# A change to a kernel

A Trainium2 kernel in raw Bass. Each change is traced through the code before it is run; then its result is given, and at the end why.

## The inputs

From the reference program:

~~~python
kernel_name = 'mk_rec_standalone_d1_rec_r8_527e33'
~~~

The reference program's inputs, by name, type and shape:

~~~text
r_uid: int32 [512]
r_mid: int32 [512]
r_cat: int32 [512]
r_historical_mid: int32 [512, 200]
r_historical_cat: int32 [512, 200]
r_mask: int32 [512, 200]
L0_rec_user_table: float32 [12500, 64]
L0_rec_mat_table: float32 [125000, 64]
L0_rec_cat_table: float32 [1000, 64]
L0_rec_lau_w1: float32 [512, 256]
L0_rec_lau_b1: float32 [256]
L0_rec_lau_w2: float32 [256, 128]
L0_rec_lau_b2: float32 [128]
L0_rec_lau_w3: float32 [128, 1]
L0_rec_lau_b3: float32 [1]
L0_rec_bn0_g: float32 [448]
L0_rec_bn0_b: float32 [448]
L0_rec_mlp_w1: float32 [448, 512]
L0_rec_mlp_b1: float32 [512]
L0_rec_bn1_g: float32 [512]
L0_rec_bn1_b: float32 [512]
L0_rec_mlp_w2: float32 [512, 256]
L0_rec_mlp_b2: float32 [256]
L0_rec_bn2_g: float32 [256]
L0_rec_bn2_b: float32 [256]
L0_rec_mlp_w3: float32 [256, 2]
L0_rec_mlp_b3: float32 [2]
~~~

## The kernel

This version passes the check below. Parts that the changes do not touch are left out, as marked.

~~~python
from collections import namedtuple
from contextlib import ExitStack
import concourse.bass as bass
from concourse import mybir
F32 = mybir.dt.float32
I32 = mybir.dt.int32
BF16 = mybir.dt.bfloat16
F16 = mybir.dt.float16
ALU = mybir.AluOpType
ACT = mybir.ActivationFunctionType
AX = mybir.AxisListType
P = 128
B, T, E = 512, 200, 64
D = 2 * E
C = B // P
H1, H2 = 256, 128
M1 = H1 // P
G = 4
S = B // (4 * G)
HALVES = 2
SLOTS = HALVES * P
W = 32
RINGS = 4
BODY = 16
LOADS = 2
LAG = 6
F1, F2, NOUT = 512, 256, 2
GROUPS = (slice(0, 1), slice(1, C))
SPAN = (8, 24)
SINCE = (0, 8)
# ... lines 31 to 34 left out
NEVER = -2.0 ** 56
# ... lines 36 to 41 left out
SORTED = Plan(units=S, halves=1, tiles=(range(0, 4), range(4, 7), range(7, 10), range(10, 13)),
              by_product=(2, 2, 2, 2), late=(1, 1, 2, 2), windows=firsts(WIDTHS), peel=S, ring=4, pairs=2)
GENERAL = Plan(units=2 * S, halves=2, tiles=tuple(range(4 * a, 4 * a + 4) for a in range(4)),
               by_product=(1, 2, 2, 2), late=None, windows=firsts([[P] * G] * 4), peel=4, ring=2, pairs=1)
MOST = max(SORTED.by_product)
MADE = max(sum(plan.by_product) for plan in (SORTED, GENERAL))
TILES = 16
POS = TILES * W
for plan in (SORTED, GENERAL):
# ... lines 51 to 53 left out
class At:
    def __init__(self, plan, base, j):
        self.plan, self.base, self.j = plan, base, j
# ... lines 57 to 60 left out
        self.turn = base * (BODY // 4 // plan.ring) + unit // plan.ring
        self.load_turn = base * (BODY // 4 // LOADS) + unit // LOADS
        self.half = unit % plan.halves
        self.column = base * (BODY // 4 // plan.halves) + unit // plan.halves
# ... lines 65 to 70 left out
    def made(self):
# ... lines 72 to 82 left out
def rec_kernel(nc, r_uid, r_mid, r_cat, r_historical_mid, r_historical_cat, r_mask, user_table,
# ... lines 84 to 92 left out
    with ctx:
# ... lines 94 to 98 left out
        def sem(name):
            return ctx.enter_context(nc.semaphore(name))
        ident = sb("ident", [P, P])
        ones_t = sb("ones_t", [P, T])
        ones = ones_t[:, 0:P]
        w1_raw = sb("w1_raw", [P, 4, H1])
        w_cur = sb("w_cur", [P, H1])
# ... lines 106 to 128 left out
        stack = sb("stack", [P, W])
        class_of = sb("class_of", [P, 3, G, W + 8])
# ... lines 131 to 150 left out
        rank = sb("rank", [P, C])
        reached = sb("reached", [P, C, 16])
        row_class = sb("row_class", [P, C])
        row_turn = sb("row_turn", [P, C])
        in_turn = sb("in_turn", [P, C, S])
        perm = sb("perm", [P, C, B])
# ... lines 157 to 159 left out
        perm_t = sb("perm_t", [P, 4, B], BF16)
        turned = sb("turned", [P, 2, 2, TILES * W + W])
        cat_small = sb("cat_small", [P, 2, W * MADE], F16)
# ... lines 163 to 165 left out
        user_tok = sb("user_tok", [P, C, E])
        cur_t = sb("cur_t", [P, B])
        user_t = sb("user_t", [P, B])
# ... lines 169 to 178 left out
        neg_scores = sb("neg_scores", [P, POS])
        neg_max = sb("neg_max", [P, 1])
        exps = sb("exps", [P, POS])
# ... lines 182 to 188 left out
        rank_of = spent_t1[:, 0:2 * B].rearrange("p (k b) -> p k b", k=2)
        key_diag = spent_t1[:, 2 * B:3 * B].rearrange("p (c q) -> p c q", c=C)
        in_class = spent_t1[:, 3 * B:4 * B].rearrange("p (c q) -> p c q", c=C)
        apart = weights
        signs = mask_term
        w_base = exps[:, 0:H1]
# ... lines 195 to 217 left out
        bn_scale = sb("bn_scale", [P, 10])
        half_out, result, result_rest = [spent_w[:, k * 4 * NOUT:(k + 1) * 4 * NOUT].rearrange(
# ... lines 220 to 226 stand in the diff
        ps_z2 = bank("ps_z2")
        ps_soft = bank("ps_soft")
        ps_pool = bank("ps_pool")
        ps_out = (ps_pool, ps_soft)
        ps_order = ps_base
        pool_rows = ps_pool[:, 0:D]
# ... lines 233 to 236 left out
        loaded_lau = sem("loaded_lau")
# ... lines 238 to 240 left out
        tables_ready = sem("tables_ready")
# ... lines 242 to 244 left out
        user_gathered = sem("user_gathered")
        vec = sem("vec")
        edges_turned = sem("edges_turned")
        edges_ready = sem("edges_ready")
        counts_ready = sem("counts_ready")
        sort_key_ready = sem("sort_key_ready")
        diag_ready = sem("diag_ready")
        keys_spread = sem("keys_spread")
# ... lines 253 to 260 stand in the diff
        excess_ready = sem("excess_ready")
        most_flipped = sem("most_flipped")
# ... lines 263 to 267 left out
        cat_stored = sem("cat_stored")
        parts_ready = sem("parts_ready")
        params_ready = sem("params_ready")
        halved = sem("halved")
        sums_done = sem("sums_done")
        biases_ready = sem("biases_ready")
# ... lines 274 to 278 left out
        base_ready = sem("base_ready")
        user_flipped = sem("user_flipped")
        user_ready = sem("user_ready")
        perm_turned = sem("perm_turned")
        perm_taken = sem("perm_taken")
        idx_copied = sem("idx_copied")
        gathered = [[sem(f"gathered{r}_{a}") for a in range(4)] for r in range(RINGS)]
        cats_loaded = [sem(f"cats_loaded{k}") for k in range(LOADS)]
# ... lines 287 to 321 left out
        order_ready = sem("order_ready")
        stored = sem("stored")
# ... lines 324 to 330 stand in the diff
        def hist_pair(plan):
            size = plan.pairs * G * W * plan.tiles[3].stop
            return hist_t_all[:, 0:size].rearrange("p (k g w) -> p k g w", k=plan.pairs, g=G)
        def walk(eng, plan, tick, then=None):
# ... lines 335 to 346 left out
        def wait(eng, semaphore, count):
            if not isinstance(count, int) or count > 0:
                eng.wait_ge(semaphore, count)
        def counting(eng, semaphore):
            count = 0
            def chain(ins, more=False):
                nonlocal count
                count += 1
                ins.then_inc(semaphore, 1)
                if not more:
                    eng.wait_ge(semaphore, count)
            return chain
        def spread_loop(sp, plan):
            made = W * sum(plan.by_product)
            def load(t):
                wait(sp, one_hot_ready, 4 * (t.n - LOADS + 1))
                if plan.halves == 1:
# ... lines 364 to 375 stand in the diff
                store(1)
            for n in range(min(plan.peel, plan.units)):
                load(At(plan, 0, 4 * n))
                if plan.halves == 1 and n == SINCE[1] - 2:
# ... lines 380 to 385 left out
        def _(sp):
            for k, src in enumerate((r_uid, r_mid, r_cat)):
                sp.dma_start(own_raw[:, k, :], src.rearrange("(p c) -> p c", c=C)).then_inc(loaded_own, 16)
            for k, src in enumerate((r_historical_mid, r_historical_cat)):
                sp.dma_start(tok_raw[:, k, :, :], src.rearrange("(p c) t -> p c t", c=C)).then_inc(loaded_tok, 16)
            sp.dma_start(w1_raw[:, :, :], lau_w1.rearrange("(k p) n -> p k n", p=P)).then_inc(loaded_lau, 16)
            sp.dma_start(b1_col[:, :], lau_b1.rearrange("(m p) -> p m", p=P)).then_inc(loaded_lau, 16)
            sp.dma_start(w2_sb[:, :, :], lau_w2.rearrange("(k p) n -> p k n", p=P)).then_inc(loaded_lau, 16)
            sp.dma_start(b2_col[:, :], lau_b2.rearrange("(p a) -> p a", a=1)).then_inc(loaded_lau, 16)
            sp.dma_start(w3_sb[:, :], lau_w3).then_inc(loaded_lau, 16)
            sp.dma_start(b3_all[:, :],
                         lau_b3.rearrange("(a n) -> a n", a=1).broadcast_to([P, 1])).then_inc(loaded_lau, 16)
            for k, src in enumerate((bn0_g, bn0_b)):
                sp.dma_start(bn0[0:E, k, 0:1], src[0:E].rearrange("(p a) -> p a", a=1)).then_inc(loaded_mlp, 16)
                sp.dma_start(bn0[:, k, 1:4], src[E:].rearrange("(c p) -> p c", p=P)).then_inc(loaded_mlp, 16)
            sp.dma_start(cat_f, cat_table.rearrange("(k p) e -> p k e", p=KP)).then_inc(loaded_cat, 16)
            for k, (g1, g2) in enumerate(((bn1_g, bn2_g), (bn1_b, bn2_b))):
                sp.dma_start(bn1[:, k, :], g1.rearrange("(c p) -> p c", p=P)).then_inc(loaded_mlp, 16)
                sp.dma_start(bn2[:, k, :], g2.rearrange("(c p) -> p c", p=P)).then_inc(loaded_mlp, 16)
            sp.dma_start(mw1[0:E, 0, :], mlp_w1[0:E, :]).then_inc(loaded_mlp, 16)
            sp.dma_start(mw1[:, 1:4, :], mlp_w1[E:, :].rearrange("(c p) n -> p c n", p=P)).then_inc(loaded_mlp, 16)
            sp.dma_start(mb1[:, :], mlp_b1.rearrange("(m p) -> p m", p=P)).then_inc(loaded_mlp, 16)
            sp.dma_start(mw2[:, :, :], mlp_w2.rearrange("(k p) n -> p k n", p=P)).then_inc(loaded_mlp, 16)
            sp.dma_start(mb2[:, :], mlp_b2.rearrange("(m p) -> p m", p=P)).then_inc(loaded_mlp, 16)
            sp.dma_start(mw3[:, :, :], mlp_w3.rearrange("(k p) n -> p k n", p=P)).then_inc(loaded_mlp, 16)
            sp.dma_start(mb3[:, :],
                         mlp_b3.rearrange("(a n) -> a n", a=1).broadcast_to([P, NOUT])).then_inc(loaded_mlp, 16)
            sp.wait_ge(most_ready, 1)
# ... lines 414 to 417 left out
            sp.wait_ge(order_ready, 1)
            sp.dma_start(out.rearrange("(p c) n -> p (c n)", c=C),
                         in_order[:, :, :].rearrange("p c n -> p (c n)")).then_inc(stored, 16)
            sp.wait_ge(stored, 16)
        def gather(pool, dst, table, idx, done):
            pool.indirect_dma_start(dst, None, table[:, :],
                                    bass.IndirectOffsetOnAxis(idx, axis=0)).then_inc(done, 16)
# ... lines 425 to 448 left out
        def _(pool):
            pool.memset(ident[:, :], 0.0).then_inc(consts_ready, 1)
# ... lines 451 to 467 left out
            pool.memset(edges[:, 4, :, 4:], 1.0).then_inc(tables_ready, 1)
            pool.memset(class_of[:, :, :, :], -1.0).then_inc(tables_ready, 1)
# ... lines 470 to 477 left out
            pool.wait_ge(tables_ready, 2)
# ... lines 479 to 491 left out
            last.then_inc(tables_ready, 1)
            pool.wait_ge(own_idx_ready, 3)
            for c in range(C):
                gather(pool, own_tok[:, c, 0:E], mat_table, own_idx[:, 1, c:c + 1], own_gathered)
                gather(pool, own_tok[:, c, E:D], cat_table, own_idx[:, 2, c:c + 1], own_gathered)
            for c in range(C):
# ... lines 498 to 506 stand in the diff
            with pool.Else():
                gather_loop(pool, SORTED)
        def mlp1(pe, m, chunks):
            for k in chunks:
                size = CHUNKS[k][1]
                last = pe.matmul(ps_z1[m // 2][m % 2][:, :], mw1[0:size, k, m * P:(m + 1) * P],
                                 x0[0:size, k, :], start=(k == 0), stop=(k == 3))
            return last
        def hold(pe, bank, count):
            for _ in range(count):
                pe.matmul(bank[:, :], perm_t[:, 0, 0:P], perm_t[:, 0, :], start=True, stop=True)
        def spread(pe, bank_of, kind, rows, window_of):
            for a in range(4):
                for g in range(G):
                    first, width, column = window_of(a, g)
# ... lines 522 to 530 left out
        def tensor_loop(pe, plan):
# ... lines 532 to 534 left out
            def tick(t):
# ... lines 536 to 574 left out
                if z.a == 0 and z.within:
                    wait(pe, pooled_taken, z.n)
                    if isinstance(z.n, int) and z.n == 0:
                        pe.wait_ge(user_ready, 1)
# ... lines 579 to 594 left out
                if z.a == 0 and z.within:
                    wait(pe, rows_ready, z.n + 1)
                    pe.matmul(pool_cols, pooled_rows[:, :], stack[:, :], start=True, stop=True).then_inc(rows_flipped, 1)
# ... lines 598 to 612 left out
                    pe.wait_ge(slots_turned, 4)
                    mlp1(pe, 0, (0,))
                if isinstance(t.q, int) and t.q == quarters + LAG - 1:
# ... lines 616 to 621 stand in the diff
                if plan.halves == 1 and t == SPREAD[0]:
                    pe.wait_ge(slots_turned, 3)
                    pe.wait_ge(small_ready, 2)
                    spread(pe, ps_slots, 0, GROUPS[1], sorted_window)
            walk(pe, plan, tick, then)
# ... lines 627 to 648 stand in the diff
            pe.wait_ge(tables_ready, 1)
            for k in range(5):
                last = pe.matmul(ps_hist[:, k:k + 1], edges[:, k, :, :].rearrange("a g x -> a (g x)")[:, 0:P],
                                 ones[0:1, 0:1], start=True, stop=True)
            last.then_inc(edges_turned, 1)
            pe.wait_ge(diag_ready, C)
            pe.matmul(ps_soft[:, :], ones[:, :], key_diag[:, :, :].rearrange("p c q -> p (c q)"),
                      start=True, stop=True).then_inc(keys_spread, 1)
            pe.wait_ge(loaded_lau, 96)
            pe.wait_ge(halved, 4)
# ... lines 659 to 678 stand in the diff
                pe.wait_ge(tok_ready, 2)
                pe.wait_ge(setup_done, M1)
                for h in range(2):
# ... lines 682 to 688 stand in the diff
                                         key_diag[:, c, :], in_turn[:, c, :], start=(c == 0), stop=(c == C - 1))
                last.then_inc(counted, 1)
                pe.wait_ge(levels_ready, 1)
                pe.wait_ge(biases_ready, 3)
                pe.wait_ge(slots_turned, 4)
                pe.wait_ge(small_ready, 2)
                pe.wait_ge(levels_ready, 2)
# ... lines 696 to 704 stand in the diff
                flip_own(pe)
                pe.wait_ge(levels_ready, 1)
                pe.wait_ge(biases_ready, 3)
# ... lines 708 to 742 left out
        def std(act, first, count, turn):
            cols = slice(first, first + count)
            act.wait_ge(var_ready, turn)
            act.activation(bn_std[:, cols], bn_mv[:, cols, 1], ACT.Sqrt, bias=eps_col[:, :]).then_inc(std_ready, 1)
        def take_own(act):
            act.wait_ge(own_flipped, 1)
            act.activation(cur_t[:, :], ps_hist[:, :], ACT.Copy).then_inc(cur_ready, 1)
            for m in range(M1):
                act.wait_ge(shared_done, 1 + m)
# ... lines 752 to 760 stand in the diff
                last = act.activation(cat_small[:, turn, made], bank[:, stop - (made.stop - made.start):stop], ACT.Copy)
            last.then_inc(small_ready, 1)
        def scalar_loop(act, plan):
            per_unit = plan.tiles[3].stop
            hist_t = hist_pair(plan)
            def copy_idx(t):
                wait(act, pooled, t.n - plan.ring + 1)
                if plan.halves == 1:
                    turn = 1 if not isinstance(t.n, int) or t.n >= SINCE[1] else 0
                else:
                    turn = t.half
                act.activation(idx_ring[:, t.slot, :, 0:per_unit],
                               turned[:, :, turn, bass.ds(t.column, per_unit, W)],
                               ACT.Copy).then_inc(idx_copied, 1)
            def tick(t):
# ... lines 776 to 778 left out
                if z.within:
                    wait(act, z2_done, z.q - 1)
                    for m in range(M1):
# ... lines 782 to 785 left out
                        for g in range(G):
                            width = plan.windows[z.a][g][1]
                            last = act.activation(t1[:, z.two, m, at:at + width], ps_z1[0][m][:, at:at + width],
                                                  ACT.Tanh, scale=0.5,
                                                  bias=z1_bias[:, m, bass.ds(z.row(g), 1)])
# ... lines 791 to 793 left out
                if z.within:
# ... lines 795 to 797 left out
                    act.activation(hist_t[:, z.pair, :, W * tiles.start:W * tiles.stop].rearrange(
                        "p g (u c) -> p u g c", c=W),
                        ps_hist[:, 0:P * len(tiles)].rearrange("p (u g c) -> p u g c", g=G, c=W),
                        ACT.Copy).then_inc(hist_taken, 1)
                z = t.ago(3)
                if z.within:
# ... lines 804 to 806 left out
                    act.activation(t2[:, z.two, 0:total], ps_z2[:, 0:total], ACT.Tanh, bias=z2_bias[:, :],
                                   scale=0.25).then_inc(t2_ready, 1)
                z = t.ago(7)
                if z.a == 0 and z.within:
                    wait(act, neg_scores_ready, z.n + 1)
                    wait(act, weights_ready, z.n)
                    act.activation(exps[:, 0:per_unit * W], neg_scores[:, 0:per_unit * W], ACT.Exp, scale=-1.0,
                                   bias=neg_max[:, :], accum_out=exp_sum[:, :]).then_inc(exps_ready, 1)
                z = t.ago(8)
                if z.a == 0 and z.within:
                    wait(act, pooled, z.n + 1)
                    wait(act, rows_flipped, z.n)
                    act.activation(pooled_rows[:, :], pool_rows, ACT.Copy).then_inc(rows_ready, 1)
# ... lines 820 to 834 left out
            if plan.halves == 1:
                take_own(act)
            if plan.halves == 2:
                act.wait_ge(counted, 2)
                act.activation(count_level[:, :].rearrange("p (s h) -> p h s", h=2),
# ... lines 840 to 845 stand in the diff
                if plan.halves == 1 and t == SPREAD[0] + 1:
                    act.wait_ge(slots_turned, 4)
            walk(act, plan, tick, then)
        @block.scalar
        def _(act):
            act.dma_start(tok_raw[:, 2, :, :], r_mask.rearrange("(p c) t -> p c t", c=C)).then_inc(loaded_mask, 16)
            act.wait_ge(edges_turned, 1)
            act.activation(edge_col[:, :], ps_hist[:, 0:5], ACT.Copy).then_inc(edges_ready, 1)
# ... lines 854 to 859 left out
            for c in range(C):
                act.activation(key_diag[:, c, :], ident[:, :], ACT.Copy, scale=sort_key[:, c:c + 1])                   .then_inc(diag_ready, 1)
            act.wait_ge(keys_spread, 1)
            for c in range(C):
                others = ps_soft[:, 0:P] if c == 0 else ps_soft[:, P:B]
                if c > 0:
# ... lines 866 to 871 stand in the diff
            act.activation(b2_half[:, :], b2_col[:, :], ACT.Copy, scale=0.5).then_inc(halved, 1)
            act.wait_ge(halved, 3)
            act.activation(w3_half, ones[:, :], ACT.Copy, scale=w3_col[:, :]).then_inc(halved, 1)
            act.wait_ge(cleared, 2)
            act.activation(w3_alt[:, :, 0], ones[:, 0:W // 2], ACT.Copy, scale=w3_col[:, :]).then_inc(biases_ready, 1)
            act.wait_ge(sums_done, 1)
            act.activation(z2_bias[:, :], ps_z2[:, 0:1], ACT.Identity, scale=0.25,
                           bias=b2_half[:, :]).then_inc(biases_ready, 1)
# ... lines 880 to 899 stand in the diff
                scalar_loop(act, GENERAL)
            with act.Else():
                scalar_loop(act, SORTED)
            def scaled(k, y, bank):
                act.wait_ge(scale_ready, k + 1)
                act.activation(y, bank[:, :], ACT.Identity, scale=bn_scale[:, 4 + k:5 + k],
                               bias=bn_off[:, 4 + k:5 + k]).then_inc(normed, 1)
# ... lines 907 to 913 left out
        def moments(dve, chain, first, sources, done=None, turn=0):
            for k, x in enumerate(sources):
                if done is not None:
                    dve.wait_ge(done, turn + k + 1)
# ... lines 918 to 922 left out
        def gains(dve, chain, first, count, affine, own, bias=None):
# ... lines 924 to 944 left out
        def pooled_moments(dve, chain, part):
            turns = (slice(0, S - 1), slice(S - 1, S))[part]
            for k in range(2):
                columns = pooled_t[:, k, :].rearrange("p (r s) -> p r s", s=S)[:, :, turns]
                chain(dve.bn_stats(bn_pooled[:, k, 6 * part:6 * part + 6], columns), k == 0 or part == 0)
        def norm_inputs(dve, chain, first, sources):
            gains(dve, chain, first, 2, bn0, first)
            for k, x in enumerate(sources, first):
# ... lines 953 to 967 stand in the diff
        def start_group(dve, chain, tok_group):
            group = GROUPS[tok_group]
            for k in range(2):
                chain(dve.tensor_tensor(tok_int[:, k, group, :], tok_int[:, k, group, :],
                                        tok_wrap[:, k, group, :], ALU.add), True)
# ... lines 973 to 976 left out
        def shift_group(dve, chain, tok_group, bit, halves=range(2)):
            group = GROUPS[tok_group]
            at = (slice(None), group)
            by, old, new = 1 << bit, bit % 2, 1 - bit % 2
            if 0 in halves:
                chain(dve.tensor_scalar(moving[at], shift[:, old, group, :], by, None, ALU.bitwise_and))
                chain(dve.copy_predicated(key[:, group, 0:T - by], moving[:, group, by:T], key[:, group, by:T]),
                      bit < BITS - 1)
            if 1 in halves and bit < BITS - 1:
                chain(dve.scalar_tensor_tensor(out=shift[:, new, group, :], in0=moving[at], scalar=0,
                                               in1=shift[:, old, group, :], op0=ALU.is_equal, op1=ALU.mult))
                chain(dve.copy_predicated(shift[:, new, group, 0:T - by], moving[:, group, by:T],
                                          shift[:, old, group, by:T]))
        def end_group(dve, chain, tok_group):
            group = GROUPS[tok_group]
            chain(dve.tensor_single_scalar(part[:, 0, group, :], key[:, group, :], CAT_BITS,
                                           ALU.logical_shift_right), True)
            chain(dve.tensor_single_scalar(part[:, 1, group, :], key[:, group, :], (1 << CAT_BITS) - 1,
                                           ALU.bitwise_and))
            for k in range(2):
                last = dve.tensor_copy(tok[:, k, group, 0:T], part[:, k, group, :])
            last.then_inc(tok_ready, 1)
# ... lines 999 to 1007 stand in the diff
                dve.wait_ge(small_ready, turn + 1)
            dve.transpose(turned[:, kind, turn, 0:width], bank[:, 0:width]).then_inc(slots_turned, 1)
        def vector_loop(dve, plan):
            units = plan.units
            width = W * plan.tiles[3].stop
            hist = hist_ring(plan)
            own_chain = counting(dve, own_steps)
            def tick(t):
                z = t.ago(1)
                if z.within:
# ... lines 1018 to 1020 left out
                    dve.tensor_reduce(hist[:, z.slot, last - count:last, E:D],
                                      ps_hist[:, 0:count * 3 * E].rearrange("p (u a e) -> p u e a", a=3, e=E),
                                      AX.X, ALU.add).then_inc(cats_taken, 1)
                z = t.ago(8)
                if z.a == 0 and z.within:
                    wait(dve, exps_ready, z.n + 1)
                    wait(dve, pooled, z.n)
                    dve.tensor_scalar(safe_sum[:, :], exp_sum[:, :], edge_col[:, 2 + plan.halves:3 + plan.halves], None,
                                      ALU.add).then_inc(safe_sum_ready, 1)
# ... lines 1030 to 1034 left out
                    dve.tensor_scalar(exps[:, 0:width], exps[:, 0:width], inv_sum[:, :], None,
                                      ALU.mult).then_inc(exps_scaled, 1)
                    wait(dve, exps_scaled, z.n + 1)
                    dve.nop(nofuse=True)
                    dve.transpose(weights[:, 0:width], exps[:, 0:width]).then_inc(weights_ready, 1)
                if t.within:
                    count = t.products()
                    wait(dve, cats_done, t.q - 1)
                    wait(dve, cats_loaded[t.load], 16 * (t.load_turn + 1))
# ... lines 1044 to 1049 left out
                if isinstance(t.q, int) and t.q == 4:
                    dve.wait_ge(user_ready, 1)
# ... lines 1052 to 1059 left out
                if z.a == 0 and z.within:
                    dve.tensor_scalar(mask_term[:, 0:width], slot_level[:, 0:width],
                                      count_level[:, bass.ds(z.n, 1)], score_bias[:, :],
                                      ALU.add, ALU.min).then_inc(mask_term_ready, 1)
# ... lines 1064 to 1072 left out
                if z.within:
                    wait(dve, z1_done, M1 * (z.q - 1))
                    if isinstance(z.q, int) and z.q == 0:
                        dve.wait_ge(base_ready, 1)
# ... lines 1077 to 1082 left out
                if z.a == 0 and z.within:
                    wait(dve, rows_flipped, z.n + 1)
                    rows = 4 // plan.halves
                    to = pooled_t[:, :, :].rearrange("p k (a g s) -> p k a g s", a=4, g=G)
                    to = to[:, :, rows * z.half:rows * (z.half + 1), :, bass.ds(z.column, 1)]
                    for kind in range(2):
                        last = dve.tensor_copy(to[:, kind, :, :, :].rearrange("p a g s -> p a (g s)"),
                                               pool_cols.rearrange("p (g a k) -> p k a g", g=G, k=2)[:, kind, 0:rows, :])
                    last.then_inc(pooled_taken, 1)
            group_chain = counting(dve, group_steps)
            def then(t):
                if t == 0:
# ... lines 1095 to 1109 stand in the diff
                        shift_group(dve, group_chain, 1, half // 2, (half % 2,))
                if t == PACK:
                    end_group(dve, group_chain, 1)
                for kind in (1, 0):
                    if t == SPREAD[kind] + 1:
# ... lines 1115 to 1121 stand in the diff
                end_group(dve, group_chain, 1)
                dve.wait_ge(counted, 1)
                dve.wait_ge(keys_spread, 1)
                for h, to in enumerate((in_class, key_diag)):
# ... lines 1126 to 1128 left out
                    last.then_inc(members_ready, 1)
# ... lines 1130 to 1132 left out
                dve.wait_ge(levels_ready, 2)
            else:
                for kind in (1, 0):
                    turn_slots(dve, 0, kind, ps_z1[0][kind], width)
            dve.wait_ge(loaded_cat, 16)
            own_chain(dve.tensor_copy(cat_part[:, :, 0, :], cat_f))
            own_chain(dve.tensor_tensor(cat_rest[:, 0, :, :], cat_f, cat_part[:, :, 0, :], ALU.subtract))
            own_chain(dve.tensor_copy(cat_part[:, :, 1, :], cat_rest[:, 0, :, :]))
# ... lines 1141 to 1146 stand in the diff
            walk(dve, plan, tick, then)
            dve.wait_ge(pooled_taken, units)
            if plan.halves == 2:
# ... lines 1150 to 1152 left out
        def _(dve):
# ... lines 1154 to 1157 left out
            dve.memset(rank_of[:, :, :], -1.0).then_inc(cleared, 1)
            dve.memset(w3_alt[:, :, :], 0.0).then_inc(cleared, 1)
            dve.wait_ge(loaded_own, 48)
            for k, size in enumerate((NU, NM, NC)):
                chain(dve.tensor_scalar(own_wrap[:, k, :], own_raw[:, k, :], 0, size, ALU.is_lt, ALU.mult), k < 2)
            chain(dve.tensor_tensor(own_sum[:, :, :], own_wrap[:, :, :], own_raw[:, :, :], ALU.add))
            for k, size in enumerate((NU, NM, NC)):
                dve.tensor_scalar(own_idx[:, k, :], own_sum[:, k, :], 0, size - 1,
                                  ALU.max, ALU.min).then_inc(own_idx_ready, 1)
# ... lines 1167 to 1173 stand in the diff
            start_group(dve, chain, 0)
            for bit in range(2):
                shift_group(dve, chain, 0, bit)
            dve.wait_ge(ahead_ready, C)
            dve.wait_ge(tables_ready, 3)
            for k, group in enumerate(GROUPS):
                rows = P * (group.stop - group.start)
                dve.tensor_scalar(rank[:, group], ahead[:, group], -0.5, (rows - 1) / 2,
                                  ALU.mult, ALU.add).then_inc(rank_ready, 1)
# ... lines 1183 to 1217 stand in the diff
                vector_loop(dve, SORTED)
            for k in range(2):
# ... lines 1220 to 1252 left out
            dve.tensor_tensor(parts[2], result_rest[:, :, :], parts[1], ALU.subtract).then_inc(result_ready, 1)
            dve.wait_ge(ordered, 1)
            dve.tensor_reduce(in_order[:, :, :], ps_order[:, 0:C * 3 * NOUT].rearrange(
                "p (c x n) -> p c n x", c=C, x=3), AX.X, ALU.add).then_inc(order_ready, 1)
# ... lines 1257 to 1273 left out
~~~

## The check

Each version is built for the chip and then run in the instruction-level simulator with its race detector on. The run must end, and the outputs must be finite and agree with the reference within bounds. A version can fail by a data race, a semaphore race, a deadlock, NaN or inf, wrong values, a read of memory that it has not written, or a refusal by the build. The simulator fills memory that was never written with NaN and refuses most reads of bytes that still belong to an earlier tile. The race detector takes semaphore waits and drains, with what follows from them, as order. Queue order serves between TensorE's matmuls and transposes, except in the row-tile case below; on another engine it does not order a compute instruction's write after an earlier compute instruction's read, whatever the distance. It also counts as data races, when nothing orders them, two engines on one PSUM bank and 32-partition quadrant, reads included; two matmuls from different row tiles of one tiling mode into one bank and quadrant; and two Pool instructions in which different Q7 cores both read or both write the same 16 partitions, the cores being counted from each operand's start partition. A wait on an engine's compute instruction covers its earlier compute instructions. Most reads of SBUF or PSUM bytes last written under another tensor's name are refused, padding included.

## Change 1, to the kernel above

~~~diff
--- before.py
+++ after.py
@@ -220,7 +220,7 @@
             "p (a n) -> p a n", a=4) for k in range(3)]
         result_parts = sb("result_parts", [P, 4, 3, NOUT], BF16)
         in_order = sb("in_order", [P, C, NOUT])
-        cat_slots = nc.dram_tensor("cat_slots", [2, P, W * MADE], F16).ap()
+        cat_slots = nc.dram_tensor("cat_slots", [2, S, G, W * MADE], F16).ap()
         ps_hist = bank("ps_hist")
         ps_z1 = [[bank(f"ps_z1_{k}_{m}") for m in range(M1)] for k in range(2)]
         ps_base, ps_slots = ps_z1[1]
@@ -253,8 +253,9 @@
         abs_ready = sem("abs_ready")
         ahead_ready = sem("ahead_ready")
         rank_ready = sem("rank_ready")
-        perm_first = sem("perm_first")
-        perm_rest = sem("perm_rest")
+        class_ready = sem("class_ready")
+        perm_ready = sem("perm_ready")
+        in_class_ready = sem("in_class_ready")
         members_ready = sem("members_ready")
         counted = sem("counted")
         levels_ready = sem("levels_ready")
@@ -324,7 +325,7 @@
         block = ctx.enter_context(nc.Block())
         LOADED_MLP = 16 * 15
         CONSTS = 6
-        PACK, SPREAD = 19, (22, 20)
+        PACK, SPREAD = 18, (21, 19)
         def hist_ring(plan):
             size = plan.ring * plan.tiles[3].stop * D
             return hist_all[:, 0:size].rearrange("p (r u d) -> p r u d", r=plan.ring, d=D)
@@ -364,12 +365,15 @@
                     turn = 1 if t.n >= SINCE[1] else 0
                 else:
                     turn = t.half
-                rows = cat_slots[turn].rearrange("(g s) x -> s g x", g=G)[bass.ds(t.column, 1), :, 0:made]
+                rows = cat_slots[turn, bass.ds(t.column, 1), :, 0:made]
+                if plan.halves == 1 and t.n == 1:
+                    sp.wait_ge(cats_loaded[0], 16)
                 sp.dma_start(cat_rows[:, t.load, :, 0:made], rows.broadcast_to([KP, G, made]))\
                   .then_inc(cats_loaded[t.load], 16)
             def store(turn):
                 sp.wait_ge(small_ready, turn + 1)
-                sp.dma_start(cat_slots[turn, :, 0:made], cat_small[:, turn, 0:made]).then_inc(cat_stored, 16)
+                sp.dma_start(cat_slots[turn, :, :, 0:made].rearrange("s g x -> g s x"),
+                             cat_small[:, turn, 0:made]).then_inc(cat_stored, 16)
                 sp.wait_ge(cat_stored, 16 * (turn + 1))
             store(0)
             if plan.halves == 2:
@@ -498,9 +502,6 @@
                 gather(pool, user_tok[:, c, :], user_table, own_idx[:, 0, c:c + 1], user_gathered)
             pool.iota(ramp[:, :], [[1, POS]], base=0, channel_multiplier=0,
                       allow_small_or_imprecise_dtypes=True).then_inc(tables_ready, 1)
-            pool.wait_ge(loaded_lau, 96)
-            pool.tensor_tensor(w_cur[:, :], w1_raw[:, 0, :], w1_raw[:, 2, :], ALU.add).then_inc(params_ready, 1)
-            pool.tensor_tensor(w_base, w1_raw[:, 1, :], w1_raw[:, 2, :], ALU.subtract).then_inc(params_ready, 1)
             pool.wait_ge(most_ready, 1)
             with pool.If(pool.value_load(most[0:1, 0:1], min_val=0, max_val=T + P) > P):
                 gather_loop(pool, GENERAL)
@@ -616,6 +617,20 @@
                     mlp1(pe, 2, (0, 1))
                     mlp1(pe, 3, (0, 1))
             def then(t):
+                if t == 0:
+                    pe.wait_ge(user_gathered, 16 * C)
+                    pe.wait_ge(levels_ready, 1)
+                    for c in range(C):
+                        last = pe.matmul(ps_pool[0:E, :], user_tok[:, c, :], perm[:, c, :],
+                                         start=(c == 0), stop=(c == C - 1))
+                    last.then_inc(user_flipped, 1)
+                if 1 <= t <= 4:
+                    wait(pe, perm_taken, t - 1)
+                    for c in range(C):
+                        last = pe.transpose(ps_slots[:, c * P:(c + 1) * P], perm[:, c, (t - 1) * P:t * P], ident[:, :])
+                    last.then_inc(perm_turned, 1)
+                if t == 7:
+                    pe.wait_ge(perm_taken, 4)
                 if plan.halves == 1 and t == SPREAD[1]:
                     pe.wait_ge(tok_ready, 2)
                     spread(pe, ps_slots, 1, GROUPS[1], sorted_window)
@@ -627,22 +642,15 @@
         def flip_own(pe):
             pe.wait_ge(own_gathered, 16 * 2 * C)
             pe.wait_ge(edges_ready, 1)
-            pe.wait_ge(perm_first, 1)
-            pe.wait_ge(perm_rest, C - 1)
+            pe.wait_ge(perm_ready, C)
             for c in range(C):
                 last = pe.matmul(ps_hist[:, :], own_tok[:, c, :], perm[:, c, :], start=(c == 0), stop=(c == C - 1))
             last.then_inc(own_flipped, 1)
             pe.wait_ge(cur_ready, 1)
             pe.wait_ge(params_ready, 1)
-            pe.wait_ge(perm_taken, 4)
             for m in range(M1):
                 last = pe.matmul(ps_z1[1][m][:, :], w_cur[:, m * P:(m + 1) * P], cur_t[:, :], start=True, stop=True)
                 last.then_inc(shared_done, 1)
-            pe.wait_ge(user_gathered, 16 * C)
-            pe.wait_ge(levels_ready, 1)
-            for c in range(C):
-                last = pe.matmul(ps_pool[0:E, :], user_tok[:, c, :], perm[:, c, :], start=(c == 0), stop=(c == C - 1))
-            last.then_inc(user_flipped, 1)
         @block.tensor
         def _(pe):
             pe.wait_ge(consts_ready, CONSTS)
@@ -659,20 +667,14 @@
             for m in range(M1):
                 pe.matmul(ps_z2[:, 0:1], w2_sb[:, m, :], ones[:, 0:1], start=(m == 0), stop=(m == M1 - 1))
             pe.matmul(ps_z2[:, 1:2], w3_half, ones[:, 0:1], start=True, stop=True).then_inc(sums_done, 1)
-            pe.wait_ge(members_ready, 2)
+            pe.wait_ge(in_class_ready, 1)
+            pe.wait_ge(members_ready, 1)
             for c in range(C):
                 last = pe.matmul(ps_pool[:, 0:S], in_class[:, c, :], in_turn[:, c, :],
                                  start=(c == 0), stop=(c == C - 1))
             last.then_inc(counted, 1)
             pe.wait_ge(excess_ready, 1)
             pe.transpose(ps_soft[0:1, 0:P], excess[:, :], ident[:, :]).then_inc(most_flipped, 1)
-            pe.wait_ge(perm_first, 1)
-            pe.wait_ge(perm_rest, C - 1)
-            for a in range(4):
-                for c in range(C):
-                    last = pe.transpose(ps_z1[a // 2][a % 2][:, c * P:(c + 1) * P], perm[:, c, a * P:(a + 1) * P],
-                                        ident[:, :])
-                last.then_inc(perm_turned, 1)
             pe.wait_ge(most_ready, 1)
             with pe.If(pe.value_load(most[0:1, 0:1], min_val=0, max_val=T + P) > P):
                 flip_own(pe)
@@ -682,7 +684,7 @@
                     for kind in (1, 0):
                         spread(pe, ps_z1[h][kind], kind, slice(0, C), lambda a, g: (
                             SLOTS * (a - 2 * h), SLOTS, P * a + W * g if a // 2 == h else None))
-                pe.wait_ge(members_ready, 4)
+                pe.wait_ge(members_ready, 3)
                 for h in range(2):
                     for c in range(C):
                         last = pe.matmul(ps_soft[:, h * S:(h + 1) * S], in_class[:, c, :] if h == 0 else
@@ -696,9 +698,7 @@
                 pe.wait_ge(parts_ready, 1)
                 tensor_loop(pe, GENERAL)
             with pe.Else():
-                pe.wait_ge(perm_taken, 4)
-                pe.wait_ge(biases_ready, 3)
-                hold(pe, ps_z2, 8)
+                pe.wait_ge(perm_ready, 1)
                 pe.wait_ge(tok_ready, 1)
                 for kind in (1, 0):
                     spread(pe, ps_z1[0][kind], kind, GROUPS[0], sorted_window)
@@ -752,9 +752,6 @@
                 act.activation(z1_bias[:, m, :], ps_z1[1][m][:, :], ACT.Identity, scale=0.5,
                                bias=b1_half[:, m:m + 1]).then_inc(setup_done, 1)
             act.wait_ge(setup_done, M1)
-            act.wait_ge(user_flipped, 1)
-            act.wait_ge(vec, 1)
-            act.activation(user_t[0:E, :], ps_pool[0:E, :], ACT.Copy).then_inc(user_ready, 1)
         def take_cats(act, plan, turn, bank):
             for a in range(4):
                 made, stop = At(plan, 0, a).made(), W * plan.tiles[a].stop
@@ -840,6 +837,13 @@
                                ps_soft[:, 0:2 * S].rearrange("p (h s) -> p h s", h=2),
                                ACT.Copy, scale=BIG).then_inc(levels_ready, 1)
             def then(t):
+                if t == 0:
+                    act.wait_ge(user_flipped, 1)
+                    act.wait_ge(vec, 1)
+                    act.activation(user_t[0:E, :], ps_pool[0:E, :], ACT.Copy).then_inc(user_ready, 1)
+                if 2 <= t <= 5:
+                    act.wait_ge(perm_turned, t - 1)
+                    act.activation(perm_t[:, t - 2, :], ps_slots[:, :], ACT.Copy).then_inc(perm_taken, 1)
                 if plan.halves == 1 and t == SPREAD[1] + 1:
                     act.wait_ge(slots_spread, 3)
                     take_cats(act, plan, 1, ps_slots)
@@ -866,6 +870,15 @@
                     act.wait_ge(ahead_ready, c)
                 act.activation(signs[:, 0:P if c == 0 else B - P], others, ACT.Sign, scale=-1.0,
                                bias=sort_key[:, c:c + 1], accum_out=ahead[:, c:c + 1]).then_inc(ahead_ready, 1)
+            act.wait_ge(class_ready, 1)
+            act.wait_ge(tables_ready, 3)
+            for c in range(C):
+                act.activation(apart[:, c * P:(c + 1) * P], class_of[:, 0, :, :].rearrange("p g x -> p (g x)")[:, 0:P],
+                               ACT.Abs, scale=-1.0, bias=row_class[:, c:c + 1]).then_inc(abs_ready, 1)
+            act.wait_ge(abs_ready, C)
+            act.activation(in_class[:, :, :].rearrange("p c q -> p (c q)"), apart[:, :], ACT.Relu, scale=-1.0,
+                           bias=ones[:, 0:1]).then_inc(in_class_ready, 1)
+            act.wait_ge(in_class_ready, 1)
             act.wait_ge(loaded_lau, 96)
             act.activation(w3_col[:, :], w3_sb[:, :], ACT.Copy, scale=0.5).then_inc(halved, 1)
             act.activation(b1_half[:, :], b1_col[:, :], ACT.Copy, scale=0.5).then_inc(halved, 1)
@@ -880,20 +893,17 @@
             act.activation(score_bias[:, :], ps_z2[:, 1:2], ACT.Identity, bias=b3_all[:, :]).then_inc(biases_ready, 1)
             act.wait_ge(rank_ready, 2)
             act.wait_ge(tables_ready, 3)
-            for c in range(1, C):
-                if c > 1:
-                    act.wait_ge(perm_rest, c - 1)
-                act.activation(apart[:, :], rank_of[:, 1, :], ACT.Abs, scale=-1.0,
+            for c in range(C):
+                if c > 0:
+                    act.wait_ge(perm_ready, c)
+                act.activation(apart[:, :], rank_of[:, min(c, 1), :], ACT.Abs, scale=-1.0,
                                bias=rank[:, c:c + 1]).then_inc(abs_ready, 1)
-                act.wait_ge(abs_ready, c)
+                act.wait_ge(abs_ready, C + c + 1)
                 act.activation(perm[:, c, :], apart[:, :], ACT.Relu, scale=-1.0,
-                               bias=ones[:, 0:1]).then_inc(perm_rest, 1)
+                               bias=ones[:, 0:1]).then_inc(perm_ready, 1)
             act.wait_ge(counted, 1)
             act.wait_ge(excess_ready, 1)
             act.activation(count_level[:, 0:S], ps_pool[:, 0:S], ACT.Copy, scale=BIG).then_inc(levels_ready, 1)
-            for a in range(4):
-                act.wait_ge(perm_turned, a + 1)
-                act.activation(perm_t[:, a, :], ps_z1[a // 2][a % 2][:, :], ACT.Copy).then_inc(perm_taken, 1)
             act.wait_ge(biases_ready, 3)
             act.wait_ge(most_ready, 1)
             with act.If(act.value_load(most[0:1, 0:1], min_val=0, max_val=T + P) > P):
@@ -953,15 +963,17 @@
                 dve.tensor_scalar(x0[:, k, :], x, bn_scale[:, k:k + 1], bn_off[:, k:k + 1],
                                   ALU.mult, ALU.subtract).then_inc(x0_ready, 1)
         BITS = (T - 1).bit_length()
-        HALF_SHIFTS = [range(0)] * 3 + [range(half, half + 1) for half in range(2 * BITS)]
+        HALF_SHIFTS = [range(0)] * 2 + [range(half, half + 1) for half in range(2 * BITS)]
         assert len(HALF_SHIFTS) == PACK < SPREAD[1] < SPREAD[0] - 1 < 4 * (SINCE[1] - SORTED.ring) + 6
-        def prepare(dve, chain, tok_group):
+        def wrap_group(dve, chain, tok_group):
             group = GROUPS[tok_group]
             for k, size in enumerate((NM, NC)):
                 chain(dve.tensor_scalar(tok_wrap[:, k, group, :], tok_raw[:, k, group, :], 0, size,
                                         ALU.is_lt, ALU.mult), True)
                 chain(dve.tensor_scalar(tok_int[:, k, group, :], tok_raw[:, k, group, :], -size, size - 1,
-                                        ALU.max, ALU.min), True)
+                                        ALU.max, ALU.min), k == 0)
+        def count_missing(dve, chain, tok_group):
+            group = GROUPS[tok_group]
             for c in range(group.start, group.stop):
                 chain(dve.tensor_tensor_scan(gap[:, c, :], ones_t[:, :], mask_f[:, c, :], 0.0,
                                              ALU.add, ALU.subtract), c < group.stop - 1)
@@ -999,9 +1011,9 @@
         def level_slots(dve, chain, column):
             chain(dve.tensor_scalar(neg_scores[:, :], ramp[:, :], edge_col[:, column:column + 1], 0.5,
                                     ALU.subtract, ALU.add))
-            chain(dve.tensor_scalar(exps[:, :], neg_scores[:, :], 0.0, NEVER, ALU.is_lt, ALU.mult))
+            chain(dve.tensor_scalar(apart[:, :], neg_scores[:, :], 0.0, NEVER, ALU.is_lt, ALU.mult))
             chain(dve.scalar_tensor_tensor(out=slot_level[:, :], in0=neg_scores[:, :], scalar=-BIG,
-                                           in1=exps[:, :], op0=ALU.mult, op1=ALU.add))
+                                           in1=apart[:, :], op0=ALU.mult, op1=ALU.add))
         def turn_slots(dve, turn, kind, bank, width):
             dve.wait_ge(slots_spread, 2 * turn + 2 - kind)
             if kind == 1:
@@ -1095,15 +1107,12 @@
                     dve.wait_ge(cur_ready, 1)
                     dve.wait_ge(setup_done, M1)
                     dve.tensor_copy(ps_base[:, 0:H1], w_base).then_inc(base_ready, 1)
-                    dve.wait_ge(tables_ready, 4)
-                    dve.wait_ge(edges_ready, 1)
-                    dve.wait_ge(base_ready, 1)
-                    level_slots(dve, group_chain, 0 if plan.halves == 1 else 2)
+                if t == 3:
+                    group_chain(dve.tensor_reduce(stack[:, :], ident[:, :].rearrange("p (g i) -> p i g", i=W),
+                                                  AX.X, ALU.add), True)
                 if plan.halves == 2:
                     return
                 if t == 1:
-                    prepare(dve, group_chain, 1)
-                if t == 2:
                     start_group(dve, group_chain, 1)
                 if t < PACK:
                     for half in HALF_SHIFTS[t]:
@@ -1115,7 +1124,7 @@
                         turn_slots(dve, 1, kind, ps_slots, width)
             if plan.halves == 2:
                 group_chain(dve.memset(tok[:, :, :, T:], 0.0), True)
-                prepare(dve, group_chain, 1)
+                count_missing(dve, group_chain, 1)
                 start_group(dve, group_chain, 1)
                 for half in range(2 * BITS):
                     shift_group(dve, group_chain, 1, half // 2, (half % 2,))
@@ -1141,6 +1150,12 @@
             own_chain(dve.tensor_tensor(cat_rest[:, 1, :, :], cat_rest[:, 0, :, :], cat_part[:, :, 1, :], ALU.subtract))
             own_chain(dve.tensor_copy(cat_part[:, :, 2, :], cat_rest[:, 1, :, :]))
             dve.sem_inc(parts_ready, 1)
+            dve.wait_ge(perm_ready, C)
+            dve.wait_ge(tables_ready, 4)
+            dve.wait_ge(edges_ready, 1)
+            level_slots(dve, group_chain, 0 if plan.halves == 1 else 2)
+            if plan.halves == 1:
+                count_missing(dve, group_chain, 1)
             dve.wait_ge(params_ready, 2)
             dve.wait_ge(biases_ready, 3)
             dve.wait_ge(levels_ready, 1)
@@ -1167,7 +1182,8 @@
             dve.wait_ge(consts_ready, CONSTS)
             dve.wait_ge(counts_ready, 1)
             dve.wait_ge(loaded_tok, 32)
-            prepare(dve, chain, 0)
+            wrap_group(dve, chain, 0)
+            count_missing(dve, chain, 0)
             dve.wait_ge(counts_ready, C)
             dve.scalar_tensor_tensor(out=sort_key[:, :], in0=counts[:, :], scalar=float(B), in1=later_key[:, :],
                                      op0=ALU.mult, op1=ALU.add).then_inc(sort_key_ready, 1)
@@ -1183,35 +1199,33 @@
             dve.wait_ge(rank_ready, 2)
             chain(dve.tensor_tensor(reached[:, :, :], rank[:, :].rearrange("p (c i) -> p c i", i=1).broadcast_to(
                 [P, C, 16]), first_rank[:, :, :], ALU.is_ge))
-            chain(dve.tensor_reduce(row_class[:, :], reached[:, :, :], AX.X, ALU.add))
+            dve.tensor_reduce(row_class[:, :], reached[:, :, :], AX.X, ALU.add).then_inc(class_ready, 1)
+            dve.wait_ge(class_ready, 1)
             for k, group in enumerate(GROUPS):
                 chain(dve.scalar_tensor_tensor(out=row_turn[:, group], in0=row_class[:, group], scalar=-float(SPAN[k]),
                                                in1=rank[:, group], op0=ALU.mult, op1=ALU.add), k == 0)
             for c in range(C):
-                last = dve.tensor_scalar(in_class[:, c, :], class_of[:, 0, :, :].rearrange("p g x -> p (g x)")[:, 0:P],
-                                         row_class[:, c:c + 1], None, ALU.is_equal)
-            last.then_inc(members_ready, 1)
-            for c in range(C):
                 last = dve.tensor_scalar(in_turn[:, c, :], turn_of[:, min(c, 1), :], row_turn[:, c:c + 1],
                                          counts[:, c:c + 1], ALU.is_equal, ALU.mult)
             last.then_inc(members_ready, 1)
-            dve.tensor_scalar(perm[:, 0, :], rank_of[:, 0, :], rank[:, 0:1], None, ALU.is_equal).then_inc(perm_first, 1)
-            for bit in range(2, 4):
-                shift_group(dve, chain, 0, bit)
+            shift_group(dve, chain, 0, 2)
+            shift_group(dve, chain, 0, 3, (0,))
             dve.wait_ge(counted, 1)
             dve.wait_ge(edges_ready, 1)
             chain(dve.tensor_reduce(fullest[:, :], ps_pool[:, 0:S], AX.X, ALU.max))
             dve.tensor_scalar(excess[:, :], fullest[:, :], edge_col[:, 1:2], 0.0,
                               ALU.subtract, ALU.max).then_inc(excess_ready, 1)
-            for bit in range(4, 6):
-                shift_group(dve, chain, 0, bit)
+            shift_group(dve, chain, 0, 3, (1,))
             dve.wait_ge(most_flipped, 1)
             chain(dve.tensor_reduce(most[:, :], ps_soft[0:1, 0:P], AX.X, ALU.max))
             dve.sem_inc(most_ready, 1)
-            for bit in range(6, BITS):
+            for bit in range(4, BITS):
                 shift_group(dve, chain, 0, bit)
             end_group(dve, chain, 0)
-            chain(dve.tensor_reduce(stack[:, :], ident[:, :].rearrange("p (g i) -> p i g", i=W), AX.X, ALU.add), True)
+            dve.wait_ge(loaded_lau, 96)
+            dve.tensor_tensor(w_cur[:, :], w1_raw[:, 0, :], w1_raw[:, 2, :], ALU.add).then_inc(params_ready, 1)
+            dve.tensor_tensor(w_base, w1_raw[:, 1, :], w1_raw[:, 2, :], ALU.subtract).then_inc(params_ready, 1)
+            wrap_group(dve, chain, 1)
             with dve.If(dve.value_load(most[0:1, 0:1], min_val=0, max_val=T + P) > P):
                 vector_loop(dve, GENERAL)
             with dve.Else():
~~~

### Trace

1. Hunks in order.
- `cat_slots` becomes [2, S, G, W*MADE].
- `perm_first`/`perm_rest` give way to `class_ready`, `perm_ready`, `in_class_ready`.
- PACK and SPREAD each drop by one.
- SP's load and store views change, and a wait on `cats_loaded[0]` is added.
- Pool loses the `w_cur` add and the `w_base` subtract.
- The PE `then` gains the user flip (t=0, ps_pool) and perm transposes (t=1..4, `ps_slots`); both leave the setup code.
- PE waits on `in_class_ready` and renumbered `members_ready`; the Else branch loses a `hold`.
- ACT moves the `user_t` copy and perm_t copies into `then`, and builds `in_class` and all of `perm` through `apart`.
- DVE splits `prepare`, writes level temporaries to `apart`, moves `level_slots`, `count_missing` and `stack`, and takes over `w_cur`/`w_base`.

2. DRAM layout. S = 512/16 = 32, G = 4. The old row was g*32+s, read as "(g s) x -> s g x". The store view "s g x -> g s x" visits g outer and s inner, so partition 32g+s lands at [s, g]. The load `cat_slots[turn, bass.ds(t.column, 1), :, 0:made]` is [1, 4, made], broadcast to [KP, G, made]. Values agree. The store pairs [4, 32, made] with [128, made]: equal element counts but different shapes. The Trainium skill describes the two sides' slowest dims separately and takes a k dividing both, so unequal splits are natural to the hardware (4 and 128 give k = 4). Whether the builder wants equal shapes is not printed, so some risk remains.

3. SP wait. SORTED has peel = S, so t.n is an int. Load 0 increments `cats_loaded[0]` to 16, and load 1 waits for 16 first. The next increment of that semaphore is load 2, issued later by the same SP. It cannot hang, nor can another increment meet it.

4. ACT `in_class`. Row c of `apart` is columns 128c..128c+127, with bias `row_class` after `class_ready` 1. The Relu waits `abs_ready` 4, and 1-|d| on integer classes gives 1 only on equality. ACT waits `in_class_ready` before going on, so the next Abs into `apart` follows the Relu's read. In the perm loop, c=0 waits `abs_ready` 4+0+1 = 5 before Relu; c=1 waits `perm_ready` 1, then 6; c=3 waits `perm_ready` 3, then 8. `rank_of[:, min(c, 1), :]` is 512 wide, like POS. Every write after read has a wait.

5. Can the earlier place of ACT's class wait deadlock? `class_ready` needs `rank_ready`, which needs `ahead_ready` C, incremented by ACT just above. PE stands at `halved` 4, needing ACT to go on; ACT needs only DVE and Pool's `tables_ready` 3. DVE then waits `counted`, from PE after `sums_done`. No cycle exists.

6. members_ready: one increment after `in_turn`, then two in GENERAL, total 3. PE waits 1, then 3. GENERAL's DVE rewrite of `in_class` follows `counted` 1, which is after PE's read, itself after ACT's write.

7. PE t=0: user flip into ps_pool. Earlier contents are read by DVE (`fullest`) and ACT (`count_level`). `levels_ready` 1 is incremented by the ACT read, and ACT had waited `excess_ready`, so both readers are covered. ACT reads at its own t=0 after `user_flipped`. PE's first pool matmul for n=0 waits `user_ready`. Does ACT's tick(0) depend on PE past then(0)? Its lagged parts are outside range at t=0, and copy_idx waits nothing there.

8. PE t=1: `wait(pe, perm_taken, 0)` is no wait, and the transposes overwrite `ps_slots` = ps_z1[1][1]. ACT read that bank in take_own for m=1. What orders them? GENERAL has `pe.wait_ge(setup_done, M1)`. In SORTED, DVE's then(0) waits `setup_done` M1 before its tick(1) one-hot work; PE's tick(1) must consume a one-hot of quarter 1 or be held by unseen waits. Those PE lines are left out, so this is plausible rather than proved. ps_base, written by DVE at t=0, is the other bank.

9. PE t=2 waits `perm_taken` 1, from ACT then(2), which needs ACT tick(2), at worst needing PE tick(2), already issued. t=3 and t=4 wait 2 and 3 likewise; ACT t=5 gives 4, and PE waits 4 at t=7. The spread into `ps_slots` at t=19 is after that. GENERAL peels 4 units, 16 quarters, enough for t=7.

10. `hold` reads `perm_t[:, 0, :]`. The printed call before the loop is deleted, which is needed since perm_t is now written at t=2. Other calls would lie in left-out lines and are not guessed at.

11. Timetable: BITS = 8, so HALF_SHIFTS has 2+16 = 18 = PACK. The assertion reads 18 < 19 < 20 < 22, true. start_group is at t=1, first half-shift at t=2. end_group at t=18 gives `tok_ready` 2 for PE at 19; ACT take_cats is at 20, and PE's second spread at 21 waits `small_ready` 2.

12. DVE `wrap_group` ends with a waited step (`k == 0` is False for k=1). Group 1 is wrapped before the If, counted before the walk and started at t=1 or directly in GENERAL. mask and counts were waited by `counts_ready` C. Aliases of tok_wrap or gap are left out.

13. w_base = exps[:, 0:256]. DVE writes it before the branch, and level_slots no longer touches `exps`, so it survives until the ps_base copy at t=0 after `params_ready` 2. level_slots writes `apart` = weights after `perm_ready` C, past ACT's last read. PE's read of w_cur waits `params_ready` 1. `loaded_lau` 96 is six DMAs.

14. `stack` is reduced at t=3 with no wait of its own. PE reads it after `rows_ready`, reached through `pooled` and DVE's later `weights_ready`, whose wait covers earlier DVE instructions. Both plans pass t=3 before the `return`.

15. Split shift: bit 3 half 0 fills `moving`, half 1 uses it after `excess` work that does not touch it; bits 4..7 follow. Each bit is done once.

16. Weighing: no certain fault appears. The riskiest access is PE's t=1 transpose into `ps_slots` against ACT's z1_bias read, closed by DVE's `dve.wait_ge(setup_done, M1)` through one-hot order; next come the store's unequal shapes. The forecast is a pass.

Verdict before the run: it passes the check (chance of passing: 71 in 100).

### Result

The version passed the check. It also gave the right result on a Trainium2 chip.

## Why change 1 passed

A near version failed with a semaphore race:

~~~text
SemaphoreRace: Activation (I-11247) waits for semaphore $124 members_ready >= 1, which can be met by DVE (I-15071) (incremented it to 1) and also by Activation (I-11245) (incremented it to 2): on hardware the wait may pass after either.
~~~

From that version to this one:

~~~diff
--- before.py
+++ after.py
@@ -256,4 +256,5 @@
         class_ready = sem("class_ready")
         perm_ready = sem("perm_ready")
+        in_class_ready = sem("in_class_ready")
         members_ready = sem("members_ready")
         counted = sem("counted")
@@ -667,5 +668,6 @@
                 pe.matmul(ps_z2[:, 0:1], w2_sb[:, m, :], ones[:, 0:1], start=(m == 0), stop=(m == M1 - 1))
             pe.matmul(ps_z2[:, 1:2], w3_half, ones[:, 0:1], start=True, stop=True).then_inc(sums_done, 1)
-            pe.wait_ge(members_ready, 2)
+            pe.wait_ge(in_class_ready, 1)
+            pe.wait_ge(members_ready, 1)
             for c in range(C):
                 last = pe.matmul(ps_pool[:, 0:S], in_class[:, c, :], in_turn[:, c, :],
@@ -683,5 +685,5 @@
                         spread(pe, ps_z1[h][kind], kind, slice(0, C), lambda a, g: (
                             SLOTS * (a - 2 * h), SLOTS, P * a + W * g if a // 2 == h else None))
-                pe.wait_ge(members_ready, 4)
+                pe.wait_ge(members_ready, 3)
                 for h in range(2):
                     for c in range(C):
@@ -876,6 +878,6 @@
             act.wait_ge(abs_ready, C)
             act.activation(in_class[:, :, :].rearrange("p c q -> p (c q)"), apart[:, :], ACT.Relu, scale=-1.0,
-                           bias=ones[:, 0:1]).then_inc(members_ready, 1)
-            act.wait_ge(members_ready, 1)
+                           bias=ones[:, 0:1]).then_inc(in_class_ready, 1)
+            act.wait_ge(in_class_ready, 1)
             act.wait_ge(loaded_lau, 96)
             act.activation(w3_col[:, :], w3_sb[:, :], ACT.Copy, scale=0.5).then_inc(halved, 1)
~~~

The easiest place to break was ACT's own wait after the Relu that builds `in_class`. That Relu reads `apart`, and the later perm loop writes `apart` again with Abs, so ACT needs the Relu's completion first. The later `act.wait_ge(halved, 3)`, met only by ACT instructions after the Relu, would also give it, so what the message reports is the ambiguous wait itself and not a data race on `apart`.

The near version counted the Relu on `members_ready`, which DVE also increments after `in_turn`. The message says ACT's wait for `members_ready >= 1` can be met by DVE (to 1) and also by ACT (to 2). DVE's increment alone could therefore release ACT while its Relu was unfinished, and the wait would prove nothing about `apart`.

Here `then_inc(in_class_ready, 1)` and `act.wait_ge(in_class_ready, 1)` use a semaphore that in the printed lines only this Relu increments. PE, which needs both producers, waits on each: `in_class_ready` 1 and `members_ready` 1. `members_ready` is now DVE's alone: one increment after `in_turn`, then two in GENERAL. Hence the later wait is 3, where it was 4.

The rule behind the message: an increment that a wait did not count, but that can meet it in place of one it counted, must be ordered after the wait or after the increments that it counted. A sum over both engines, as in the near version's PE wait for 2, names no single engine but needs both. A wait for 1 does not.

The trace in hindsight. The forecast was right. Step 4 decided it: "ACT waits in_class_ready before going on", so the next Abs follows the Relu's read. Step 6 recounts `members_ready` correctly as 1, then 3. Neither step asks who else could increment the semaphore ACT waits on, the point where the near version failed.

Step 16 ranked the `ps_slots` transposes of step 8 as riskiest and closed them through PE lines that are left out, so the one-hot ordering stays inferred. Steps 10 and 12 also touched left-out lines, which they named. The pass settles the builder's acceptance of the unequal shapes in step 2, and that the checker found the bank reuse in step 8 ordered.

To carry over. When work moves to another engine and keeps its old semaphore, check every wait below the full sum of the increments: if either engine's increment can meet it, and the other's is ordered neither after that increment nor after the wait, give the moved work its own semaphore and recount the remaining waits.
